# A change to a kernel

A Trainium2 kernel in raw Bass. Each change is traced through the code before it is run; then its result is given, and at the end why.

## The inputs

From the reference program:

~~~python
kernel_name = 'mk_decoder_preln_d1_seqx_r8_4970b2'
~~~

The reference program's inputs, by name, type and shape:

~~~text
x: float32 [4, 256, 256]
ctx_1024: float32 [4, 256, 128]
L0_attn_Wq: float32 [2048, 256]
L0_attn_Wk: float32 [512, 256]
L0_attn_Wv: float32 [512, 256]
L0_attn_Wo: float32 [256, 2048]
L0_xattn_in_proj_w: float32 [256, 128]
L0_xattn_conv_w: float32 [256, 4]
L0_xattn_conv_b: float32 [256]
L0_xattn_x_proj_w: float32 [40, 256]
L0_xattn_dt_proj_w: float32 [256, 8]
L0_xattn_dt_proj_b: float32 [256]
L0_xattn_A_log: float32 [256, 16]
L0_xattn_D: float32 [256]
L0_ffn_wq_gate: int32 [704, 256]
L0_ffn_s_gate: float32 [704]
L0_ffn_wq_up: int32 [704, 256]
L0_ffn_s_up: float32 [704]
L0_ffn_wq_down: int32 [256, 704]
L0_ffn_s_down: float32 [256]
~~~

## The kernel

This version passes the check below. Parts that the changes do not touch are left out, as marked.

~~~python
from contextlib import ExitStack
import numpy as np
import concourse.bass as bass
from concourse import mybir
F32 = mybir.dt.float32
BF16 = mybir.dt.bfloat16
I32 = mybir.dt.int32
ALU = mybir.AluOpType
ACT = mybir.ActivationFunctionType
AX = mybir.AxisListType
P = 128
B, S, HID = 4, 256, 256
H, KVH, HD = 32, 8, 64
GRP = H // KVH
TB = S // P
KT = HID // P
UNITS = B * KVH
ROT = (GRP + 1) * HD
QKC = ROT + HD
GC = (GRP + 2) * HD
NS = 16
DM = 128
DI = 256
EB = DI // P
DC = 4
DR = 8
XR = DR + 2 * NS
L = B * S
# ... lines 29 to 34 left out
LAG = 4
LAST_SCANS = [1, 2, 2, 2, 2, 2, 1, 0]
NPAR = DC + 3 + NS
def decoder_layer(nc, x, ctx_t, wqkv_t, wo_t, cos_t, sin_t, inproj_t, ssm_par, xproj_t, dtproj_t,
                  wgate_t, wup_t, wdown_t, s_gate, s_up, s_down, bc_scratch, out):
    ctx = ExitStack()
    with ctx:
        def sb(name, shape, dt=F32):
            return ctx.enter_context(nc.sbuf_tensor(name, shape, dt))
        def sem(name):
            return ctx.enter_context(nc.semaphore(name))
# ... lines 46 to 53 left out
        cos_s = sb("cos_s", [P, TB, ROT])
        sin_s = sb("sin_s", [P, TB, ROT])
# ... lines 56 to 71 left out
        mask0 = sb("mask0", [P, GRP * P], BF16)
        mask1 = sb("mask1", [P, 2 * S], BF16)
        ropec = sb("ropec", [P, TB, ROT])
        ropes = sb("ropes", [P, TB, ROT])
        qkn = sb("qkn", [P, 2, TB, QKC])
        qkt = sb("qkt", [P, 2, 3, S])
        vv = sb("vv", [P, 4, TB, HD])
        nmax = sb("nmax", [P, 2, 2 * GRP])
        rsum = sb("rsum", [P, 2, 2 * GRP])
        rinv = sb("rinv", [P, 2, 2 * GRP])
        prob0 = sb("prob0", [P, 2, GRP, P])
        prob1 = sb("prob1", [P, 2, GRP, S])
        pt = sb("pt", [P, 3, 4 * P])
        attn_t = sb("attn_t", [P, H // 2, S])
        par = sb("par", [P, EB, NPAR])
        a_neg = sb("a_neg", [P, EB, NS])
        a_exp = sb("a_exp", [P, EB, NS])
        inproj = sb("inproj", [P, DI])
        xproj = sb("xproj", [P, EB, XR])
        dtproj = sb("dtproj", [DR, DI])
        delta = sb("delta", [P, EB, L])
        du = sb("du", [P, EB, L])
        y = sb("y", [P, EB, L])
        decay = sb("decay", [P, 2, L])
        state = sb("state", [P, 2, L])
        bc = sb("bc", [P, 2, 2, L])
        ctxs = bc[:, 0, 0, :]
        u_s = bc[:, 1, :, :]
        conv_in = attn_t[:].rearrange("p a s -> p (a s)")[:, 0:EB * B * (S + DC - 1)].rearrange(
            "p (e b s) -> p e b s", e=EB, b=B)
        xdbl = attn_t[:].rearrange("p a s -> p (a s)")[0:XR, 3 * L:4 * L]
        flat_n = qkn[:].rearrange("p r t n -> p (r t n)")
# ... lines 104 to 108 left out
        gate = ropec[:].rearrange("p t n -> p (t n)")[:, 0:2 * S].rearrange("p (r s) -> p r s", r=2)
        hid_t = prob1[:].rearrange("p a b s -> p (a b s)")[:, 0:HT * S].rearrange(
            "p (h s) -> p h s", h=HT)
        ps_s = ctx.enter_context(nc.psum_tensor("ps_s", [P, 3, 512], F32))
        ps_r = ctx.enter_context(nc.psum_tensor("ps_r", [P, 2, 512], F32))
        ps_p = ctx.enter_context(nc.psum_tensor("ps_p", [P, 2, 512], F32))
        ps_o = ctx.enter_context(nc.psum_tensor("ps_o", [P, 512], F32))
        x_in, ssm_in, wqkv_in, tab_in, wo_in, ffn_in = (
            sem(n) for n in ("x_in", "ssm_in", "wqkv_in", "tab_in", "wo_in", "ffn_in"))
        wqkv_in2, ctx_in, par_in = sem("wqkv_in2"), sem("ctx_in"), sem("par_in")
        bc_out, bc_in0, bc_in1, out_done = (sem(n) for n in ("bc_out", "bc_in0", "bc_in1", "out_done"))
        bc_in = [bc_in0, bc_in1]
        consts = sem("consts")
        ln_stat, ln_rstd, ln_x = sem("ln_stat"), sem("ln_rstd"), sem("ln_x")
        xt_ps, xt_sb, xt_ready = sem("xt_ps"), sem("xt_sb"), sem("xt_ready")
        v_chain, p_chain = sem("v_chain"), sem("p_chain")
        inp_ps, inp_sb, u_done = sem("inp_ps"), sem("inp_sb"), sem("u_done")
        conv_done0, conv_done1 = sem("conv_done0"), sem("conv_done1")
        xdbl_ps, xdbl_sb, dt_ps, dt_v = sem("xdbl_ps"), sem("xdbl_sb"), sem("dt_ps"), sem("dt_v")
        sp_e, sp_w, sp_l, a_done = sem("sp_e"), sem("sp_w"), sem("sp_l"), sem("a_done")
        sp_c = sem("sp_c")
        ssm_ready = sem("ssm_ready")
        proj_done = sem("proj_done")
        qkt_done = sem("qkt_done")
        score_done = sem("score_done")
        even_done = sem("even_done")
        pt_done = sem("pt_done")
        pv_done = sem("pv_done")
        wo_done = sem("wo_done")
        rope_mul = sem("rope_mul")
        v_copied = sem("v_copied")
        nmax_done = sem("nmax_done")
        rinv_done = sem("rinv_done")
        pt_dve = sem("pt_dve")
        pt_act = sem("pt_act")
        qkt_copied = sem("qkt_copied")
        exp_done = sem("exp_done")
        attn_copied = sem("attn_copied")
        rope_add = sem("rope_add")
        norm_done = sem("norm_done")
        decay_done = sem("decay_done")
        decay_free = sem("decay_free")
        drive_done = sem("drive_done")
        hc_done = sem("hc_done")
        state_free = sem("state_free")
# ... lines 154 to 163 left out
        LAST = B - 1
        def scans(b, g):
            if g < 0:
                return [(b, g - LAG)]
            if isinstance(b, int) and b == LAST:
                at = sum(LAST_SCANS[:g]) - LAG
                return [(b, at + i) for i in range(LAST_SCANS[g])]
            return [(b, g - LAG)] if not isinstance(b, int) or b * KVH + g >= LAG else []
        mulof = lambda v, k: k * v
        block = ctx.enter_context(nc.Block())
        @block.sync
        def _(sp):
            sp.dma_start(xs[:], x.rearrange("(t p) n -> p t n", p=P)).then_inc(x_in, 16)
            sp.dma_start(xproj[:], xproj_t.rearrange("(e p) n -> p e n", p=P)).then_inc(ssm_in, 16)
            sp.dma_start(dtproj[:], dtproj_t).then_inc(ssm_in, 16)
# ... lines 179 to 183 left out
            sp.wait_ge(xdbl_sb, 2)
            sp.dma_start(bc_scratch, xdbl[DR:XR, :]).then_inc(bc_out, 16)
            sp.wait_ge(bc_out, 16)
# ... lines 187 to 206 left out
            sp.wait_ge(ssm_ready, 5)
            load_bc(1)
            with sp.Fori(0, NS // 2 - 1) as j:
                for k in range(2):
                    sp.wait_ge(hc_done, j * 4 + 2 * k + 2)
# ... lines 212 to 215 left out
            with sp.Fori(0, B) as b:
# ... lines 217 to 221 left out
        def _(pool):
            pool.sem_inc(norm_done, 1)
            nc.gpsimd.memset(half[:], -0.5).then_inc(consts, 1)
            nc.gpsimd.memset(eps[:], EPS).then_inc(consts, 1)
            nc.gpsimd.memset(ident[:], 0.0).then_inc(consts, 1)
            nc.gpsimd.memset(ident_b[:], 0.0).then_inc(consts, 1)
            nc.gpsimd.memset(mask0[:], 0.0).then_inc(consts, 1)
            nc.gpsimd.memset(mask1[:], 0.0).then_inc(consts, 1)
            nc.gpsimd.memset(conv_in[:, :, :, 0:DC - 1], 0.0).then_inc(consts, 1)
            pool.wait_ge(consts, 7)
            for m in (ident, ident_b):
                nc.gpsimd.affine_select(out=m[:], in_=m[:], compare_op=ALU.not_equal, fill=1.0, base=0,
                                        pattern=[[-1, P]], channel_multiplier=1).then_inc(consts, 1)
            m0 = mask0[:].rearrange("p (h k) -> p h k", h=GRP)
            m1 = mask1[:].rearrange("p (h t k) -> p h t k", h=2, t=TB)[:, :, 1, :]
            nc.gpsimd.affine_select(out=m0, in_=m0, compare_op=ALU.is_ge, fill=MASKED, base=0,
                                    pattern=[[0, GRP], [-1, P]], channel_multiplier=1).then_inc(consts, 1)
            nc.gpsimd.affine_select(out=m1, in_=m1, compare_op=ALU.is_ge,
                                    fill=MASKED, base=0, pattern=[[0, 2], [-1, P]],
                                    channel_multiplier=1).then_inc(consts, 1)
            pool.wait_ge(ln_stat, B * TB)
# ... lines 243 to 248 stand in the diff
            pool.wait_ge(inp_sb, 2 * EB)
            nc.gpsimd.tensor_scalar(acc, conv_in[:, 1, :, 0:S], par[:, 1, 0:1], par[:, 1, DC:DC + 1],
                                    ALU.mult, ALU.add).then_inc(conv_done1, 1)
            for j in range(1, DC):
                if j > 1:
                    pool.wait_ge(conv_done1, 2 * j - 1)
                nc.gpsimd.tensor_scalar(tap, conv_in[:, 1, :, j:j + S], par[:, 1, j:j + 1], 1.0,
# ... lines 256 to 294 stand in the diff
                pool.wait_ge(st1_done, hi * TB)
                nc.gpsimd.tensor_scalar(r, mv1[:, lo * TB:hi * TB, 1], EPS, 1.0, ALU.add, ALU.mult
                                        ).then_inc(p_chain, 1)
                pool.wait_ge(p_chain, step)
                nc.gpsimd.tensor_tensor(r, r, half[:, lo * TB:hi * TB], ALU.pow).then_inc(r1_done, 1)
            def batch(b, first, last):
                for g in range(KVH):
                    if not (last and g + 2 >= KVH):
                        add_rope(b, g + 2)
                    if not (first and g == 0):
                        for v in scans(b, g - 1):
                            add_y(*v)
                    if not (last and g + 1 >= KVH):
                        normalise(b, g + 1)
                    if last and g == 2:
                        x1_rstd(0, LAST, 2)
            batch(0, True, False)
            with pool.Fori(1, LAST) as b:
                batch(b, False, False)
            batch(LAST, False, True)
            def ffn_rstd(b):
                pool.wait_ge(st2_done, mulof(b, TB) + TB)
                nc.gpsimd.tensor_tensor(rstd2[:], mv2[:, :, 1], eps[:], ALU.add).then_inc(p_chain, 1)
                pool.wait_ge(p_chain, b + (4 if not isinstance(b, int) else 3))
                nc.gpsimd.tensor_tensor(rstd2[:], rstd2[:], half[:, 0:TB], ALU.pow).then_inc(r2_done, 1)
            ffn_rstd(0)
            x1_rstd(LAST, B, 4)
            with pool.Fori(1, B) as b:
                ffn_rstd(b)
        @block.scalar
        def _(act):
            def copy_qkt(b, g):
                u = mulof(b, KVH) + g
                slot = g - 2
                for t in range(TB):
                    act.wait_ge(qkt_done, u * 2 + t + 1)
                    bank = (5 * slot + 3 + t) % 2
                    nc.scalar.activation(qkt[:, g % 2, :, t * P:(t + 1) * P],
                                         ps_r[:, bank, 0:3 * P].rearrange("p (k s) -> p k s", k=3), ACT.Copy
                                         ).then_inc(qkt_copied, 1)
            def exps(b, g, part):
                u = mulof(b, KVH) + g
                act.wait_ge(nmax_done, u * 3 + 3 - part)
                r = g % 2
                for k in range(GRP if part == 0 else 2):
                    if part == 0:
                        o, i, c = prob0[:, r, k, :], ps_s[:, 0, k * P:(k + 1) * P], k
                    else:
                        c = GRP + 2 * (part - 1) + k
                        o, i = prob1[:, r, c - GRP, :], ps_s[:, part, k * S:(k + 1) * S]
                    nc.scalar.activation(o, i, ACT.Exp, bias=nmax[:, r, c:c + 1],
                                         accum_out=rsum[:, r, c:c + 1]).then_inc(exp_done, 1)
            def copy_pt(b, g, fill):
                u = mulof(b, KVH) + g
                act.wait_ge(pt_done, u * 3 + fill + 1)
                nc.scalar.activation(pt[:, fill, :], ps_r[:, (5 * g + fill) % 2, :], ACT.Copy
                                     ).then_inc(pt_act, 1)
            def copy_attn(b, g):
                u = mulof(b, KVH) + g
                act.wait_ge(pv_done, u + 1)
                if g == 0 and not (isinstance(b, int) and b == 0):
                    act.wait_ge(wo_done, b + 1)
                nc.scalar.activation(attn_t[:, 2 * g:2 * g + 2, :],
                                     ps_o[:].rearrange("p (k s) -> p k s", k=2), ACT.Copy
                                     ).then_inc(attn_copied, 1)
            def decays(b, g):
                u = mulof(b, KVH) + g
                n = b * (KVH // 2) + g // 2
                act.wait_ge(decay_free, u + 1)
                nc.scalar.activation(
                    decay[:, g % 2, :].rearrange("p (b s) -> p b s", b=B)[:, :, 1:],
                    delta[:, g % 2, :].rearrange("p (b s) -> p b s", b=B)[:, :, 1:],
                    ACT.Exp, scale=a_neg[:, g % 2, bass.ds(n, 1)]).then_inc(decay_done, 1)
            nc.scalar.dma_start(inproj[:], inproj_t).then_inc(ctx_in, 16)
            nc.scalar.dma_start(ctxs, ctx_t).then_inc(ctx_in, 16)
            nc.scalar.dma_start(par[:], ssm_par.rearrange("(e p) n -> p e n", p=P)).then_inc(par_in, 16)
            act.sem_inc(pt_act, 1)
            act.sem_inc(attn_copied, 1)
            act.wait_ge(consts, 7)
            for i in range(2 * EB):
                e, h = divmod(i, 2)
                act.wait_ge(inp_ps, i + 1)
                src = ps_s[:, i, :] if i < 3 else ps_o[:]
                nc.scalar.activation(conv_in[:, e, 2 * h:2 * h + 2, DC - 1:],
                                     src.rearrange("p (b s) -> p b s", b=2), ACT.Copy).then_inc(inp_sb, 1)
            for i in range(B):
                act.wait_ge(xt_ps, i + 1)
# ... lines 382 to 413 stand in the diff
                    nxt = not (last and g + 1 >= KVH)
                    if nxt:
                        exps(b, g + 1, 2)
                    copy_pt(b, g, 2)
                    if nxt:
                        exps(b, g + 1, 1)
                        exps(b, g + 1, 0)
# ... lines 421 to 427 stand in the diff
                            decays(*v)
                        if g == KVH - 2:
                            act.wait_ge(r1_done, 2)
                            silu_z(0)
                    elif not first or g + 1 >= LAG:
                        decays(b, g + 1 - LAG)
            def silu_z(b):
                if not (isinstance(b, int) and b == 0):
                    act.wait_ge(gz_done, b)
                for t in range(TB):
                    nc.scalar.activation(sz[:, t, :], x1[:, bass.ds(b * TB + t, 1), :], ACT.Silu,
                                         bias=nmr1[:, bass.ds(b * TB + t, 1)],
                                         scale=rstd1[:, bass.ds(b * TB + t, 1)]).then_inc(sz_done, 1)
            def copy_x2t(b):
                act.wait_ge(x2t_ps, b + 1)
                nc.scalar.activation(xh2_t, ps_r[:, 1, :].rearrange("p (k s) -> p k s", k=KT),
                                     ACT.Copy).then_inc(x2t_sb, 1)
            def gates(b):
                for i in range(HT):
                    act.wait_ge(gu_ps, b * HT + i + 1)
                    if not (isinstance(b, int) and b == 0 and i < 2):
                        act.wait_ge(hid_done, b * HT + i - 1)
                    m = HP[i]
                    nc.scalar.activation(gate[0:m, i % 2, :], ps_s[0:m, i % 3, 0:S], ACT.Silu,
                                         scale=sgu[0:m, 0, i:i + 1]).then_inc(gate_done, 1)
# ... lines 453 to 458 left out
            batch(0, True, False)
            with act.Fori(1, LAST) as b:
                batch(b, False, False)
            batch(LAST, False, True)
# ... lines 463 to 466 left out
            with act.Fori(1, LAST) as b:
                ffn(b, False)
            ffn(LAST, True)
        @block.vector
        def _(dve):
            chain = [0]
            def then(ins):
                chain[0] += 1
                ins.then_inc(v_chain, 1)
                dve.wait_ge(v_chain, chain[0])
            dve.sem_inc(pt_dve, 1)
            dve.sem_inc(x1_done, 1)
            dve.wait_ge(x_in, 16)
            for i in range(B * TB):
                nc.vector.bn_stats(stats[:, i, :], xs[:, i, :]).then_inc(v_chain, 1)
            chain[0] += B * TB
            dve.wait_ge(v_chain, chain[0])
            for i in range(B * TB):
                nc.vector.bn_aggr(mv[:, i, :], stats[:, i, :]).then_inc(ln_stat, 1)
            dve.wait_ge(ln_rstd, 1)
            dve.wait_ge(ln_stat, B * TB)
            for i in range(B * TB):
                nc.vector.tensor_scalar(x1[:, i, :], xs[:, i, :], mv[:, i, 0:1], rstd[:, i:i + 1],
                                        ALU.subtract, ALU.mult).then_inc(ln_x, 1)
            dve.wait_ge(xt_sb, 1)
            nc.vector.tensor_copy(xt[:], xt_all[:, :, 0:S]).then_inc(xt_ready, 1)
            def rope(b, g):
                u = mulof(b, KVH) + g
                for t in range(TB):
                    dve.wait_ge(proj_done, u * 2 + t + 1)
                    if not (isinstance(b, int) and 8 * b + g < 1):
                        dve.wait_ge(rope_add, u * 4 - 2 * (TB - 1 - t))
                    q = ps_p[:, t, 0:ROT]
                    nc.vector.tensor_tensor(ropec[:, t, :], q, cos_s[:, t, :], ALU.mult).then_inc(rope_mul, 1)
                    swapped = q.rearrange("p (h two d) -> p h two d", two=2, d=HD // 2)[:, :, ::-1, :]
                    nc.vector.tensor_tensor(
                        ropes[:, t, :].rearrange("p (h two d) -> p h two d", two=2, d=HD // 2), swapped,
                        sin_s[:, t, :].rearrange("p (h two d) -> p h two d", two=2, d=HD // 2),
                        ALU.mult).then_inc(rope_mul, 1)
                    nc.vector.tensor_copy(vv[:, g % 4, t, :], ps_p[:, t, ROT:GC]).then_inc(v_copied, 1)
            def negmax(b, g):
                u = mulof(b, KVH) + g
                for part in (2, 1, 0):
                    dve.wait_ge(score_done, u * 3 + 3 - part)
                    k, c = (GRP, 0) if part == 0 else (2, GRP + 2 * (part - 1))
                    nc.vector.tensor_reduce(nmax[:, g % 2, c:c + k],
                                            ps_s[:, part, :].rearrange("p (k s) -> p k s", k=k),
                                            AX.X, ALU.max, negate=True).then_inc(nmax_done, 1)
            def reciprocals(b, g):
                u = mulof(b, KVH) + g
                dve.wait_ge(exp_done, u * 8 + 8)
                if not (isinstance(b, int) and 8 * b + g < 2):
                    dve.wait_ge(norm_done, u * 8 - 7)
                nc.vector.reciprocal(rinv[:, g % 2, :], rsum[:, g % 2, :]).then_inc(rinv_done, 1)
# ... lines 521 to 523 left out
            nc.vector.tensor_scalar(acc, conv_in[:, 0, :, 0:S], par[:, 0, 0:1], par[:, 0, DC:DC + 1],
                                    ALU.mult, ALU.add).then_inc(conv_done0, 1)
            for j in range(1, DC):
                dve.wait_ge(conv_done0, j)
                nc.vector.scalar_tensor_tensor(acc, conv_in[:, 0, :, j:j + S], par[:, 0, j:j + 1], acc,
                                               ALU.mult, ALU.add).then_inc(conv_done0, 1)
            dve.wait_ge(tab_in, 32)
# ... lines 531 to 556 stand in the diff
                    then(nc.vector.scalar_tensor_tensor(delta[:, e, :], delta[:, e, :], 0.0, y[:, e, :],
                                                        ALU.max, ALU.add))
                    dve.wait_ge(u_done, e + 1)
                    nc.vector.tensor_tensor(du[:, e, :], delta[:, e, :], u_s[:, e, :], ALU.mult
                                            ).then_inc(ssm_ready, 1)
                    nc.vector.tensor_scalar(y[:, e, :], u_s[:, e, :], par[:, e, DC + 2:DC + 3], None, ALU.mult
                                            ).then_inc(ssm_ready, 1)
                    nc.vector.memset(decay[:, e, :].rearrange("p (b s) -> p b s", b=B)[:, :, 0:1], 0.0
                                     ).then_inc(decay_free, 1)
            def drive(b, g):
                u = mulof(b, KVH) + g
                n = b * (KVH // 2) + g // 2
                r = (g // 2) % 2
                dve.wait_ge(bc_in[r], (b * 2 + g // 4 + 1) * 32)
                dve.wait_ge(state_free, u + 1)
                nc.vector.tensor_tensor(state[:, g % 2, :], du[:, g % 2, :], bc[:, r, 0, :], ALU.mult
                                        ).then_inc(drive_done, 1)
            def scan(b, g):
                u = mulof(b, KVH) + g
                dve.wait_ge(drive_done, u + 1)
                dve.wait_ge(decay_done, u + 1)
                nc.vector.tensor_tensor_scan(state[:, g % 2, :], decay[:, g % 2, :], state[:, g % 2, :], 0.0,
                                             ALU.mult, ALU.add).then_inc(decay_free, 1)
            def times_c(b, g):
                u = mulof(b, KVH) + g
                dve.wait_ge(decay_free, u + 3)
                nc.vector.tensor_tensor(state[:, g % 2, :], state[:, g % 2, :],
                                        bc[:, (g // 2) % 2, 1, :], ALU.mult).then_inc(hc_done, 1)
            def copy_pt(b, g):
                u = mulof(b, KVH) + g
                dve.wait_ge(pt_done, u * 3 + 2)
                nc.vector.tensor_copy(pt[:, 1, :], ps_r[:, (5 * g + 1) % 2, :]).then_inc(pt_dve, 1)
# ... lines 589 to 591 left out
            def add_attention(b):
                dve.wait_ge(wo_done, b + 2)
                nc.vector.tensor_tensor(x1[:, bass.ds(b * TB, TB), :],
                                        ps_o[:].rearrange("p (t n) -> p t n", t=TB),
                                        xs[:, bass.ds(b * TB, TB), :], ALU.add).then_inc(x1_done, 1)
            def dequantise():
                dve.wait_ge(ffn_in, 16 * 9)
                nc.vector.tensor_scalar(wgu, wgu_i[:], ZERO_POINT, None, ALU.subtract).then_inc(wq_done, 1)
                for i in range(HT):
                    m = HP[i]
                    nc.vector.scalar_tensor_tensor(wdn[0:m, i, :], wdn_i[0:m, i, :], ZERO_POINT,
                                                   sdn[0:m, :], ALU.subtract, ALU.mult).then_inc(wq_done, 1)
# ... lines 604 to 611 left out
            def x1_nmr(lo, hi, step):
                dve.wait_ge(r1_done, step)
                nc.vector.scalar_tensor_tensor(nmr1[:, lo * TB:hi * TB], mv1[:, lo * TB:hi * TB, 0], -1.0,
                                               rstd1[:, lo * TB:hi * TB], ALU.mult, ALU.mult
                                               ).then_inc(r1_done, 1)
            def batch(b, first, last):
                for g in range(KVH):
                    if g == 5 and not last:
                        next_x(b)
                    if not (last and g + 2 >= KVH):
                        rope(b, g + 2)
                    if g == 0 and not first:
                        add_attention(b - 1)
                    if not (last and g + 1 >= KVH):
                        negmax(b, g + 1)
                    copy_pt(b, g)
                    units = scans(b, g)
                    if units:
                        drive(*units[0])
                        scan(*units[0])
                    if not (last and g + 1 >= KVH):
                        reciprocals(b, g + 1)
                    if units:
                        times_c(*units[0])
                    for v in units[1:]:
# ... lines 637 to 643 stand in the diff
                    if last and g == 3:
                        x1_nmr(0, LAST, 1)
                    if last and g == KVH - 2:
                        dequantise()
            dve.wait_ge(xt_sb, B)
            batch(0, True, False)
            with dve.Fori(1, LAST) as b:
                batch(b, False, False)
            batch(LAST, False, True)
            dve.wait_ge(state_free, UNITS + 2)
            def gate_z(b):
                dve.wait_ge(sz_done, b * TB + TB)
                if not (isinstance(b, int) and b == 0):
                    dve.wait_ge(gt_ps, b)
                nc.vector.tensor_tensor(gz, y[:, :, bass.ds(b * S, S)], sz, ALU.mult).then_inc(gz_done, 1)
            def norm_x2(b):
                dve.wait_ge(gt_ps, b + 1)
                nc.vector.tensor_tensor(xs[:, bass.ds(b * TB, TB), :],
                                        ps_r[:, 0, :].rearrange("p (t n) -> p t n", t=TB),
                                        x1[:, bass.ds(b * TB, TB), :], ALU.add).then_inc(x2_done, 1)
# ... lines 664 to 674 left out
                for t in range(TB):
                    nc.vector.tensor_scalar(xh2[:, t, :], xs[:, bass.ds(b * TB + t, 1), :], mv2[:, t, 0:1],
                                            rstd2[:, t:t + 1], ALU.subtract, ALU.mult).then_inc(xh2_done, 1)
            def hidden(b):
                for i in range(HT):
                    m = HP[i]
                    dve.wait_ge(gate_done, b * HT + i + 1)
                    if i == 0 and not (isinstance(b, int) and b == 0):
                        dve.wait_ge(dn_ps, b * TB)
                    nc.vector.scalar_tensor_tensor(hid_t[0:m, i, :], ps_s[0:m, i % 3, S:2 * S],
                                                   sgu[0:m, 1, i:i + 1], gate[0:m, i % 2, :],
                                                   ALU.mult, ALU.mult).then_inc(hid_done, 1)
            def result(b):
                dve.wait_ge(dn_ps, b * TB + TB)
                nc.vector.tensor_tensor(x1[:, bass.ds(b * TB, TB), :], ps_p[:, :, 0:HID],
                                        xs[:, bass.ds(b * TB, TB), :], ALU.add).then_inc(res_done, 1)
# ... lines 691 to 699 left out
            add_attention(LAST)
            x1_stats(LAST, B)
            x1_nmr(LAST, B, 3)
            ffn(0, False)
            with dve.Fori(1, LAST) as b:
                ffn(b, False)
            ffn(LAST, True)
        @block.tensor
        def _(pe):
            pe.sem_inc(wo_done, 1)
            pe.wait_ge(consts, 11)
            def transpose_x(i):
# ... lines 712 to 714 left out
                for k in range(KT):
                    for t in range(TB):
                        last = nc.tensor.transpose(ps_r[:, i % 2, k * S + t * P:k * S + (t + 1) * P],
# ... lines 718 to 720 left out
            for i in range(2 * EB):
# ... lines 722 to 727 left out
            def project(b, g):
# ... lines 729 to 732 left out
                for t in range(TB):
                    if not (isinstance(b, int) and 8 * b + g < 1):
                        pe.wait_ge(rope_mul, u * 4 - 2 * (TB - 1 - t))
                        pe.wait_ge(v_copied, u * 2 - (TB - 1 - t))
# ... lines 737 to 740 left out
            def transpose_qk(b, g):
                u = mulof(b, KVH) + g
                slot = g - 2
                for t in range(TB):
                    pe.wait_ge(rope_add, u * 4 + 2 * (t + 1))
                    bank = (5 * slot + 3 + t) % 2
                    if t == 0:
                        if isinstance(b, int) and b == 0 and g == 0:
                            pe.wait_ge(xt_sb, B)
                        else:
                            pe.wait_ge(qkt_copied, u * 2)
# ... lines 752 to 755 left out
                    for k in range(3):
                        last = nc.tensor.transpose(ps_r[:, bank, k * P:(k + 1) * P],
                                                   qkn[:, g % 2, t, k * P:(k + 1) * P], ident[:])
                    last.then_inc(qkt_done, 1)
            def scores(b, g):
                u = mulof(b, KVH) + g
                r = g % 2
                pe.wait_ge(qkt_copied, u * 2 + 2)
                first = isinstance(b, int) and 8 * b + g < 1
                def dot(bank, col, h, t, keys, **kw):
                    lo = (h % 2) * HD
                    return nc.tensor.matmul(ps_s[:, bank, col:col + keys],
                                            qkt[lo:lo + HD, r, h // 2, t * P:(t + 1) * P],
                                            qkt[lo:lo + HD, r, 2, 0:keys], start=False, **kw)
                if first:
                    pe.wait_ge(inp_sb, 2 * EB)
# ... lines 772 to 785 left out
            def transpose_p(b, g, qk_before):
                u = mulof(b, KVH) + g
                r = g % 2
                pe.wait_ge(norm_done, u * 8 + 9)
                for fill in range(3):
# ... lines 791 to 793 left out
                    elif qk_before:
                        pe.wait_ge(qkt_copied, u * 2 + 3 + fill)
                    elif fill == 0:
# ... lines 797 to 799 left out
                    for k in range(4):
                        if fill < 2:
                            h = 2 * fill + k // 2
                            src = prob0[:, r, h, :] if k % 2 == 0 else prob1[:, r, place[h], 0:P]
                        else:
                            src = prob1[:, r, place[k], P:S]
                        last = nc.tensor.transpose(ps_r[:, bank, k * P:(k + 1) * P], src, ident[:])
                    last.then_inc(pt_done, 1)
            def values(b, g):
                u = mulof(b, KVH) + g
                if not (isinstance(b, int) and 8 * b + g < 1):
# ... lines 811 to 813 left out
                pe.wait_ge(v_copied, u * 2 + 2)
                pe.wait_ge(pt_act, u * 2 + 3)
                pe.wait_ge(pt_dve, u + 2)
                for pair in range(GRP // 2):
                    for part in range(2):
                        for odd in range(2):
                            o = ps_o[odd * HD:(odd + 1) * HD, :]
                            if part == 0:
# ... lines 822 to 833 left out
                        last = nc.tensor.matmul(ps_o[:, t * HID:(t + 1) * HID], attn_t[:, k, t * P:(t + 1) * P],
                                                wo[:, k, :], start=(k == 0), stop=(k == H // 2 - 1))
                last.then_inc(wo_done, 1)
            pe.wait_ge(wqkv_in, 16)
            project(0, 0)
# ... lines 839 to 866 stand in the diff
                    transpose_p(b, g, not (last and g + 1 >= KVH))
# ... lines 868 to 873 stand in the diff
                    transpose_gz(0)
                out_project(b)
            def transpose_gz(b):
                pe.wait_ge(gz_done, b + 1)
                if isinstance(b, int) and b == 0:
# ... lines 879 to 882 left out
                for lt in range(TB):
                    for et in range(EB):
                        last = nc.tensor.transpose(ps_r[:, 0, lt * HID + et * P:lt * HID + (et + 1) * P],
                                                   gz[:, et, lt * P:(lt + 1) * P], ident[:])
                last.then_inc(gt_ps, 1)
            def transpose_x2(b):
                pe.wait_ge(xh2_done, b * TB + TB)
                if not (isinstance(b, int) and b == 0):
                    pe.wait_ge(x2t_sb, b)
                for k in range(KT):
                    for t in range(TB):
                        last = nc.tensor.transpose(ps_r[:, 1, k * S + t * P:k * S + (t + 1) * P],
                                                   xh2[:, t, k * P:(k + 1) * P], ident[:])
                last.then_inc(x2t_ps, 1)
            def gate_up(b):
                pe.wait_ge(x2t_sb, b + 1)
                for i in range(HT):
                    m = HP[i]
                    if not (isinstance(b, int) and b == 0 and i < 3):
# ... lines 902 to 908 left out
            def down(b):
                pe.wait_ge(hid_done, b * HT + HT)
                if not (isinstance(b, int) and b == 0):
                    pe.wait_ge(res_done, b)
                for t in range(TB):
                    for i in range(HT):
                        m = HP[i]
                        last = nc.tensor.matmul(ps_p[:, t, 0:HID], hid_t[0:m, i, t * P:(t + 1) * P],
                                                wdn[0:m, i, :], start=(i == 0), stop=(i == HT - 1))
                    last.then_inc(dn_ps, 1)
            def ffn(b, last):
                if not last:
                    transpose_gz(b + 1)
                gate_up(b)
# ... lines 923 to 931 stand in the diff
            with pe.Fori(1, LAST) as b:
                ffn(b, False)
            ffn(LAST, True)
def kernel(x, ctx_1024, L0_attn_Wq, L0_attn_Wk, L0_attn_Wv, L0_attn_Wo, L0_xattn_in_proj_w, L0_xattn_conv_w,
# ... lines 936 to 940 left out
    inv = (1.0 / (10000.0 ** (np.arange(0, HD, 2, dtype=np.float32) / np.float32(HD)))).astype(np.float32)
    freq = np.arange(S, dtype=np.float32)[:, None] * inv[None, :]
    cos, sin = np.cos(freq), np.sin(freq)
    scale = np.repeat(np.array([HD ** -0.5] * GRP + [1.0], np.float32), HD)
    cos_t = (np.tile(cos, (1, 2 * (GRP + 1))) * scale).astype(np.float32)
    sin_t = (np.tile(np.concatenate([-sin, sin], 1), (1, GRP + 1)) * scale).astype(np.float32)
# ... lines 947 to 976 left out
~~~

## The check

Each version is built for the chip and then run in the instruction-level simulator with its race detector on. The run must end, and the outputs must be finite and agree with the reference within bounds. A version can fail by a data race, a semaphore race, a deadlock, NaN or inf, wrong values, a read of memory that it has not written, or a refusal by the build. The simulator fills memory that was never written with NaN and refuses most reads of bytes that still belong to an earlier tile.

## Change 1, to the kernel above

~~~diff
--- before.py
+++ after.py
@@ -243,6 +243,38 @@
             nc.gpsimd.tensor_scalar(rstd[:], mv[:, :, 1], EPS, 1.0, ALU.add, ALU.mult).then_inc(p_chain, 1)
             pool.wait_ge(p_chain, 1)
             nc.gpsimd.tensor_tensor(rstd[:], rstd[:], half[:], ALU.pow).then_inc(ln_rstd, 1)
+            pool.sem_inc(state_free, 2)
+            def add_rope(b, g):
+                u = mulof(b, KVH) + g
+                for t in range(TB):
+                    pool.wait_ge(rope_mul, u * 4 + 2 * (t + 1))
+                    if t == 0 and not (isinstance(b, int) and 8 * b + g < 2):
+                        pool.wait_ge(qkt_done, u * 2 - 2)
+                    o = qkn[:, g % 2, t, :]
+                    nc.gpsimd.tensor_tensor(o[:, 0:ROT], ropec[:, t, :], ropes[:, t, :], ALU.add
+                                            ).then_inc(rope_add, 1)
+                    nc.gpsimd.tensor_tensor(o[:, ROT:QKC], ropec[:, t, ROT - HD:], ropes[:, t, ROT - HD:],
+                                            ALU.add).then_inc(rope_add, 1)
+            def normalise(b, g):
+                u = mulof(b, KVH) + g
+                pool.wait_ge(consts, 11)
+                pool.wait_ge(rinv_done, u + 1)
+                for h in range(GRP):
+                    nc.gpsimd.tensor_scalar(prob0[:, g % 2, h, :], prob0[:, g % 2, h, :],
+                                            rinv[:, g % 2, h:h + 1], 1.0, ALU.mult, ALU.mult
+                                            ).then_inc(norm_done, 1)
+                for h in range(GRP):
+                    nc.gpsimd.tensor_scalar(prob1[:, g % 2, h, :], prob1[:, g % 2, h, :],
+                                            rinv[:, g % 2, GRP + h:GRP + h + 1], 1.0, ALU.mult, ALU.mult
+                                            ).then_inc(norm_done, 1)
+            def add_y(b, g):
+                u = mulof(b, KVH) + g
+                pool.wait_ge(hc_done, u + 1)
+                pool.wait_ge(state_free, u + 1)
+                nc.gpsimd.tensor_tensor(y[:, g % 2, :], y[:, g % 2, :], state[:, g % 2, :], ALU.add
+                                        ).then_inc(state_free, 1)
+            add_rope(0, 0)
+            add_rope(0, 1)
             by_batch = lambda v: v.rearrange("p (b s) -> p b s", b=B)
             acc, tap = by_batch(du[:, 1, :]), by_batch(y[:, 1, :])
             pool.wait_ge(par_in, 16)
@@ -256,39 +288,6 @@
                                         ALU.mult, ALU.mult).then_inc(conv_done1, 1)
                 pool.wait_ge(conv_done1, 2 * j)
                 nc.gpsimd.tensor_tensor(acc, acc, tap, ALU.add).then_inc(conv_done1, 1)
-            nc.gpsimd.memset(rsum[:], 0.0).then_inc(state_free, 1)
-            nc.gpsimd.memset(rinv[:], 0.0).then_inc(state_free, 1)
-            def add_rope(b, g):
-                u = mulof(b, KVH) + g
-                for t in range(TB):
-                    pool.wait_ge(rope_mul, u * 4 + 2 * (t + 1))
-                    if t == 0 and not (isinstance(b, int) and 8 * b + g < 2):
-                        pool.wait_ge(qkt_done, u * 2 - 2)
-                    o = qkn[:, g % 2, t, :]
-                    nc.gpsimd.tensor_tensor(o[:, 0:ROT], ropec[:, t, :], ropes[:, t, :], ALU.add
-                                            ).then_inc(rope_add, 1)
-                    nc.gpsimd.tensor_tensor(o[:, ROT:QKC], ropec[:, t, ROT - HD:], ropes[:, t, ROT - HD:],
-                                            ALU.add).then_inc(rope_add, 1)
-            def normalise(b, g):
-                u = mulof(b, KVH) + g
-                pool.wait_ge(consts, 11)
-                pool.wait_ge(rinv_done, u + 1)
-                for h in range(GRP):
-                    nc.gpsimd.tensor_scalar(prob0[:, g % 2, h, :], prob0[:, g % 2, h, :],
-                                            rinv[:, g % 2, h:h + 1], 1.0, ALU.mult, ALU.mult
-                                            ).then_inc(norm_done, 1)
-                for h in range(GRP):
-                    nc.gpsimd.tensor_scalar(prob1[:, g % 2, h, :], prob1[:, g % 2, h, :],
-                                            rinv[:, g % 2, GRP + h:GRP + h + 1], 1.0, ALU.mult, ALU.mult
-                                            ).then_inc(norm_done, 1)
-            def add_y(b, g):
-                u = mulof(b, KVH) + g
-                pool.wait_ge(hc_done, u + 1)
-                pool.wait_ge(state_free, u + 1)
-                nc.gpsimd.tensor_tensor(y[:, g % 2, :], y[:, g % 2, :], state[:, g % 2, :], ALU.add
-                                        ).then_inc(state_free, 1)
-            add_rope(0, 0)
-            add_rope(0, 1)
             normalise(0, 0)
             def x1_rstd(lo, hi, step):
                 r = rstd1[:, lo * TB:hi * TB]
@@ -382,32 +381,34 @@
                 nc.scalar.activation(xt_all[:, :, i * S:(i + 1) * S],
                                      (ps_r[:, i % 2, :]).rearrange("p (k s) -> p k s", k=KT), ACT.Copy
                                      ).then_inc(xt_sb, 1)
+            copy_qkt(0, 0)
+            copy_qkt(0, 1)
+            for part in (2, 1, 0):
+                exps(0, 0, part)
+            nc.scalar.activation(a_exp[:], par[:, :, DC + 3:], ACT.Exp).then_inc(a_done, 1)
             for e, (done, n) in enumerate(((conv_done0, DC), (conv_done1, 2 * DC - 1))):
                 act.wait_ge(done, n)
                 nc.scalar.activation(u_s[:, e, :], du[:, e, :], ACT.Silu).then_inc(u_done, 1)
-            copy_qkt(0, 0)
-            copy_qkt(0, 1)
-            for i in range(2):
-                act.wait_ge(xdbl_ps, i + 1)
-                nc.scalar.activation(xdbl[:, i * 512:(i + 1) * 512], ps_p[0:XR, i, :], ACT.Copy
-                                     ).then_inc(xdbl_sb, 1)
-            for part in (2, 1, 0):
-                exps(0, 0, part)
-            nc.scalar.activation(a_exp[:], par[:, :, DC + 3:], ACT.Exp).then_inc(a_done, 1)
             def prepare_scan(g):
-                for e in range(EB):
-                    if g == 0:
-                        act.wait_ge(dt_v, 2 * (e + 1))
-                        nc.scalar.activation(decay[:, e, :], delta[:, e, :], ACT.Abs).then_inc(sp_e, 1)
-                        act.wait_ge(sp_e, 2 * e + 1)
-                        nc.scalar.activation(decay[:, e, :], decay[:, e, :], ACT.Exp, scale=-1.0
-                                             ).then_inc(sp_e, 1)
-                    elif g == 1:
-                        act.wait_ge(sp_w, e + 1)
-                        nc.scalar.activation(y[:, e, :], state[:, e, :], ACT.Ln).then_inc(sp_l, 1)
-                if g == LAG - 1:
+                if g == 0:
+                    for i in range(2):
+                        act.wait_ge(xdbl_ps, i + 1)
+                        nc.scalar.activation(xdbl[:, i * 512:(i + 1) * 512], ps_p[0:XR, i, :], ACT.Copy
+                                             ).then_inc(xdbl_sb, 1)
+                if g in (1, 2):
+                    e = g - 1
+                    act.wait_ge(dt_v, 2 * (e + 1))
+                    nc.scalar.activation(decay[:, e, :], delta[:, e, :], ACT.Abs).then_inc(sp_e, 1)
+                    act.wait_ge(sp_e, 2 * e + 1)
+                    nc.scalar.activation(decay[:, e, :], decay[:, e, :], ACT.Exp, scale=-1.0).then_inc(sp_e, 1)
+                if g in (2, 3):
+                    e = g - 2
+                    act.wait_ge(sp_w, e + 1)
+                    nc.scalar.activation(y[:, e, :], state[:, e, :], ACT.Ln).then_inc(sp_l, 1)
+                if g == 3:
+                    act.wait_ge(ssm_ready, 3)
+                if g == 4:
                     act.wait_ge(ssm_ready, 5)
-            act.wait_ge(bc_out, 16)
             def batch(b, first, last):
                 for g in range(KVH):
                     copy_pt(b, g, 0)
@@ -421,7 +422,7 @@
                     if not (last and g + 2 >= KVH):
                         copy_qkt(b, g + 2)
                     copy_attn(b, g)
-                    if first and g < LAG:
+                    if first:
                         prepare_scan(g)
                     if last:
                         for v in scans(b, g + 1) if g + 1 < KVH else []:
@@ -531,26 +532,26 @@
             rope(0, 0)
             rope(0, 1)
             negmax(0, 0)
-            for e in range(EB):
-                for h in range(2):
-                    dve.wait_ge(dt_ps, 2 * e + h + 1)
-                    nc.vector.tensor_scalar(delta[:, e, h * 512:(h + 1) * 512], ps_r[:, h, :],
-                                            par[:, e, DC + 1:DC + 2], None, ALU.add).then_inc(dt_v, 1)
             reciprocals(0, 0)
             def prepare_scan(g):
                 if g == 1:
                     dve.wait_ge(a_done, 1)
                     nc.vector.tensor_scalar(a_neg[:], a_exp[:], -1.0, None, ALU.mult).then_inc(ssm_ready, 1)
-                    for e in range(EB):
-                        dve.wait_ge(sp_e, 2 * (e + 1))
-                        nc.vector.tensor_scalar(state[:, e, :], decay[:, e, :], 1.0, None, ALU.add
-                                                ).then_inc(sp_w, 1)
-                    for e in range(EB):
-                        dve.wait_ge(sp_w, e + 1)
-                        nc.vector.scalar_tensor_tensor(decay[:, e, :], state[:, e, :], 1.0, decay[:, e, :],
-                                                       ALU.subtract, ALU.subtract).then_inc(sp_c, 1)
-                if g >= 2:
+                if g in (1, 2):
+                    e = g - 1
+                    for h in range(2):
+                        dve.wait_ge(dt_ps, 2 * e + h + 1)
+                        nc.vector.tensor_scalar(delta[:, e, h * 512:(h + 1) * 512], ps_p[:, h, :],
+                                                par[:, e, DC + 1:DC + 2], None, ALU.add).then_inc(dt_v, 1)
+                if g in (2, 3):
                     e = g - 2
+                    dve.wait_ge(sp_e, 2 * (e + 1))
+                    nc.vector.tensor_scalar(state[:, e, :], decay[:, e, :], 1.0, None, ALU.add).then_inc(sp_w, 1)
+                    dve.wait_ge(sp_w, e + 1)
+                    nc.vector.scalar_tensor_tensor(decay[:, e, :], state[:, e, :], 1.0, decay[:, e, :],
+                                                   ALU.subtract, ALU.subtract).then_inc(sp_c, 1)
+                if g in (3, 4):
+                    e = g - 3
                     dve.wait_ge(sp_c, e + 1)
                     dve.wait_ge(sp_l, e + 1)
                     then(nc.vector.tensor_tensor(y[:, e, :], y[:, e, :], decay[:, e, :], ALU.subtract))
@@ -637,7 +638,7 @@
                         drive(*v)
                         scan(*v)
                         times_c(*v)
-                    if first and g < LAG:
+                    if first:
                         prepare_scan(g)
                     if last and g == 1:
                         x1_stats(0, LAST)
@@ -839,28 +840,31 @@
             project(0, 1)
             transpose_qk(0, 0)
             transpose_qk(0, 1)
-            pe.wait_ge(ssm_in, 32)
-            pe.wait_ge(u_done, EB)
-            pe.wait_ge(rope_mul, 8)
-            pe.wait_ge(v_copied, 4)
-            for h in range(2):
-                for e in range(EB):
-                    last = nc.tensor.matmul(ps_p[0:XR, h, :], xproj[:, e, :], u_s[:, e, h * 512:(h + 1) * 512],
-                                            start=(e == 0), stop=(e == EB - 1))
-                last.then_inc(xdbl_ps, 1)
             scores(0, 0)
-            pe.wait_ge(xdbl_sb, 2)
-            pe.wait_ge(qkt_copied, 4)
-            for e in range(EB):
-                for h in range(2):
-                    if e == 1:
-                        pe.wait_ge(dt_v, h + 1)
-                    nc.tensor.matmul(ps_r[:, h, :], dtproj[:, e * P:(e + 1) * P], xdbl[0:DR, h * 512:(h + 1) * 512],
-                                     start=True, stop=True).then_inc(dt_ps, 1)
             pe.wait_ge(wqkv_in2, 16)
-            pe.wait_ge(dt_v, 2 * EB)
             project(0, 2)
-            def batch(b, last):
+            def prepare_scan(g):
+                if g < 3:
+                    pe.wait_ge(rope_mul, 4 * (g + 3))
+                    pe.wait_ge(v_copied, 2 * (g + 3))
+                if g == 0:
+                    pe.wait_ge(ssm_in, 32)
+                    pe.wait_ge(u_done, EB)
+                    for h in range(2):
+                        for e in range(EB):
+                            last = nc.tensor.matmul(ps_p[0:XR, h, :], xproj[:, e, :],
+                                                    u_s[:, e, h * 512:(h + 1) * 512],
+                                                    start=(e == 0), stop=(e == EB - 1))
+                        last.then_inc(xdbl_ps, 1)
+                    pe.wait_ge(xdbl_sb, 2)
+                if g in (1, 2):
+                    e = g - 1
+                    for h in range(2):
+                        nc.tensor.matmul(ps_p[:, h, :], dtproj[:, e * P:(e + 1) * P],
+                                         xdbl[0:DR, h * 512:(h + 1) * 512], start=True, stop=True
+                                         ).then_inc(dt_ps, 1)
+                    pe.wait_ge(dt_v, 2 * (e + 1))
+            def batch(b, first, last):
                 for g in range(KVH):
                     if not (last and g + 1 >= KVH):
                         scores(b, g + 1)
@@ -868,6 +872,8 @@
                     values(b, g)
                     if not (last and g + 2 >= KVH):
                         transpose_qk(b, g + 2)
+                    if first:
+                        prepare_scan(g)
                     if not (last and g + 3 >= KVH):
                         project(b, g + 3)
                 if last:
@@ -923,9 +929,10 @@
                 down(b)
                 if not last:
                     transpose_x2(b + 1)
-            with pe.Fori(0, LAST) as b:
-                batch(b, False)
-            batch(LAST, True)
+            batch(0, True, False)
+            with pe.Fori(1, LAST) as b:
+                batch(b, False, False)
+            batch(LAST, False, True)
             pe.wait_ge(wq_done, 1 + HT)
             transpose_x2(0)
             ffn(0, False)
~~~

### Trace

1. Hunks in order.
 - Pool: `pool.sem_inc(state_free, 2)` replaces two memsets (`rsum`, `rinv`) that gave the same count. `add_rope`, `normalise` and `add_y` move up, and `add_rope(0, 0)` and `add_rope(0, 1)` now come before the conv.
 - ACT preamble: `copy_qkt`, `exps(0, 0, ...)` and `a_exp` precede `u_done`. The xdbl copies, softplus work and waits on `ssm_ready` spread over g = 0..4, and `act.wait_ge(bc_out, 16)` goes.
 - ACT and DVE batch: the guard `first and g < LAG` becomes `first`.
 - DVE: delta, softplus and du/y work shift by group, and dt now comes from `ps_p`, not `ps_r`.
 - PE: xdbl and dt matmuls move into batch 0 through `prepare_scan`, in `ps_p`. `batch` gains `first`, and the loop runs 1..LAST after a static batch 0.

2. Pool memsets. Are `rsum` and `rinv` written before use? `accum_out=rsum[:, r, c:c + 1]` in `exps` covers all 8 columns (c = 0..3, then 4..7), and `reciprocal(rinv[:, g % 2, :], rsum[:, g % 2, :])` waits `exp_done` 8. Every column has a writer before its reader. `state_free` still starts at 2, and `drive(0,0)` needs 1.

3. Pool order. `add_rope(0,0)` waits `rope_mul` 2 and 4, from DVE `rope(0,0)`. On DVE that rope follows its own half of the conv and `tab_in`, neither of which needs Pool's conv. `add_rope(0,1)` waits 6 and 8, and DVE `rope(0,1)` waits `rope_add` 2 and 4, given by `add_rope(0,0)`. No cycle appears there. Conv then runs on Pool, and `normalise(0,0)` follows it.

4. PE and `ps_p`. At g = 0, `prepare_scan(0)` waits `rope_mul` 12 and `v_copied` 6. Unit 2 gives exactly those: 4 per unit and 2 per unit, three units (0, 1, 2), after `project(0, 2)`. So the xdbl matmuls overwrite banks whose reads have ended. `pe.wait_ge(xdbl_sb, 2)` holds `project(0, 3)` until ACT has read both banks. At g = 1 the wait is 16 and 8, which is unit 3; the dt matmuls follow, and `dt_v` 2 holds `project(0, 4)`. At g = 2 it is 20 and 10, then `dt_v` 4. The banks are ordered at each handover.

5. Can g = 0 stall? PE needs `u_done` 2. ACT gives it in the preamble after `conv_done0` 4 and `conv_done1` 7. DVE makes 1 + 3 = 4; Pool makes 1 + 2·3 = 7. ACT's earlier `copy_qkt(0,1)` and `exps(0,0)` need `transpose_qk`, `scores(0,0)` and `negmax(0,0)`, all before PE's batch. `xdbl_sb` comes from ACT at the end of its g = 0; before that ACT needs `copy_qkt(0,2)` and `copy_attn(0,0)`, which PE issues before `prepare_scan(0)`. That passes.

6. g = 1 to g = 3, by hand.
 - DVE g = 1: `a_neg` gives `ssm_ready` 1, and delta e = 0 gives `dt_v` 2. ACT g = 1 then does Abs and Exp, `sp_e` 2.
 - DVE g = 2: delta e = 1 gives `dt_v` 4; `sp_e` 2 is there; `sp_w` 1, `sp_c` 1. ACT g = 2 gives `sp_e` 4, then Ln e = 0 after `sp_w` 1, `sp_l` 1.
 - DVE g = 3: `sp_e` 4, `sp_w` 2, `sp_c` 2; then e = 0 with `sp_c` 1 and `sp_l` 1: du (`ssm_ready` 2), y (`ssm_ready` 3), and the memset of `decay[:, 0]` column 0, which gives `decay_free` 1.
 - ACT g = 3: Ln e = 1 after `sp_w` 2, then `ssm_ready` 3, then `decays(0, 0)` (since g + 1 = 4 >= LAG), which waits `decay_free` 1.
 These three groups proceed.

7. The removed `bc_out` wait. `xdbl` is `attn_t` flat 3072..4095, which is rows 12..15. `copy_attn(0, 6)` writes rows 12 and 13. Could it overtake the store to `bc_scratch`? At ACT g = 5, `decays(0, 2)` waits `decay_free` 3. If that third count is a scan's, `drive(0, 0)` came before with its wait on `bc_in[0]` 32; the loading lines are left out, but `sp.wait_ge(bc_out, 16)` precedes them in the SP stream. This depends on which instruction supplies the third count, so the `decay_free` counts need following.

8. DVE at g = 4, in program order. `rope(0, 6)`, `negmax(0, 5)`, `copy_pt(0, 4)`, then `units = scans(0, 4)`. With 0·8 + 4 >= LAG = 4, this is `[(0, 0)]`.
 - `drive(0, 0)` reads `du[:, 0]`, ready since g = 3, and waits `bc_in[0]` 32 and `state_free` 1.
 - `scan(0, 0)` waits `drive_done` 1 and `decay_done` 1 (from ACT g = 3), and adds one to `decay_free`: 1 + 1 = 2.
 - `reciprocals(0, 5)`.
 - `times_c(0, 0)` issues `dve.wait_ge(decay_free, u + 3)`, so 3.
 
9. Who can supply the third count? The printed increments of `decay_free` are the two memsets in DVE `prepare_scan` and the scans. The memset for e = 1 now belongs to `if g in (3, 4): e = g - 3`, so g = 4. In `batch`, `if first: prepare_scan(g)` stands after `times_c(*units[0])` in the same DVE stream. The next scan, `scan(0, 1)`, belongs to g = 5. Both are behind the blocked wait on the one engine that would issue them.

10. Does another engine add to it? ACT only waits on it in `decays`; no printed Pool, PE or SP line increments it. The constant fits this: before the change both memsets ran at g = 2 and g = 3, giving 2, and `scan(0,0)` gave 3, precisely what `times_c(0,0)` asks. Now it stands at 2. The left-out DVE lines cannot be read, but the old count leaves no spare increment: one extra would have let `times_c(0,0)` pass without its own scan.

11. What stops with it. ACT at g = 4 waits `ssm_ready` 5, but e = 1 of DVE has not run, so it holds 3. SP waits `ssm_ready` 5 for `load_bc(1)`. Pool's `add_y(0, 0)` waits `hc_done` 1. PE soon lacks `rope`, `negmax` and `exps` results. Nothing outside DVE can release `decay_free`.

12. Remaining places. PE's loop split keeps b = 0..3 in order, and `b` is passed as an int only for the static batches. New operands are legal: DVE reads `ps_p` with SBUF scalars, the dt matmul output is 512 fp32, one bank. Step 7's overwrite is never reached, since ACT stops at g = 4.

13. Weighing. The stall in steps 8 to 10 depends on no timing: the wait for 3 precedes, in one in-order stream, the instruction that would raise 2 to 3. No earlier race was found in the prints. The forecast is a deadlock in batch 0, group 4, at `times_c(0, 0)`.

Verdict before the run: it deadlocks (chance of passing: 3 in 100).

### Result

The version failed with a data race.

~~~text
RaceCondition: Single-core race (core 0)
READ(du) without proper synchronization with prior op WRITE(du) which is DVE instruction #101, but this READ is only synchronized with DVE instructions through #100.
Prior Instruction I-1913 : DVE TensorTensor wait:S[u_done]>=1 out=[dt.float32@du_set:[[2048, 128], [1, 1024]]] in=[dt.float32@delta_set:[[2048, 128], [1, 1024]], dt.float32@bc_set+2048:[[4096, 128], [1, 1024]]] op=AluOpType.mult  update:S[ssm_ready]++1
Current Instruction I-1936 : DVE TensorTensor wait:S[state_free]>=1 out=[dt.float32@state_set:[[2048, 128], [1, 1024]]] in=[dt.float32@du_set:[[2048, 128], [1, 1024]], dt.float32@bc_set:[[4096, 128], [1, 1024]]] op=AluOpType.mult  update:S[drive_done]++1
~~~

## Trying a fix

The message names two DVE instructions. I-1913 writes `du` for e = 0 at g = 3; I-1936 is `drive(0, 0)` at g = 4. The write is DVE #101, the read is synchronised only through #100. Nothing on DVE waits on `ssm_ready`. Before the change, e = 1 also ran ahead of `drive(0, 0)`, and its `then` waits on `v_chain` covered the earlier write. `if g in (3, 4): e = g - 3`, called after the units, puts e = 1 behind that read. The same misplacement gives the deadlock of steps 8 to 10: `decay_free` is 1 + 1 = 2 where `times_c(0, 0)` asks 3. A repair can supply both a covering wait and the second memset. Running e = 1 just before `drive(0, 0)` does; a lone wait on `ssm_ready` would leave the deadlock.

~~~diff
--- before.py
+++ after.py
@@ -627,4 +627,6 @@
                         negmax(b, g + 1)
                     copy_pt(b, g)
+                    if first and g == LAG:
+                        prepare_scan(g)
                     units = scans(b, g)
                     if units:
@@ -639,5 +641,5 @@
                         scan(*v)
                         times_c(*v)
-                    if first:
+                    if first and g != LAG:
                         prepare_scan(g)
                     if last and g == 1:
~~~

The e = 1 waits need only `sp_c` 2 and `sp_l` 2, from g = 3, so no cycle forms. Its `v_chain` waits cover the e = 0 write, and its memset raises `decay_free` to 2 before `scan(0, 0)` makes 3. ACT gets `ssm_ready` 5 at g = 4, and the `bc_out` ordering of step 7 then holds through `decays(0, 2)`. The risk is a later fault that batch 0 hid, in left-out waits now built with static `b`; it looks small. Chance of passing: 87 in 100.

The patched version passed the check.

The run shows neither a race nor a hang; it does not test the two hunks apart, and the patched version was not run on a chip. The patch cures the fault for the check. In program order e = 1 now precedes `drive(0, 0)` and `reciprocals(0, 5)`. "Nothing on DVE waits on `ssm_ready`" holds for printed lines only. The e = 1 waits are not "only" two: `dve.wait_ge(u_done, e + 1)` is a third, met earlier.

## Why change 1 failed

The deciding rule, from the message: order in one DVE queue is not synchronisation. A read needs an explicit drain, or a wait that covers the write: a wait on the write or on a later compute instruction of that queue, directly or through another engine. Before the change the e = 1 `then(...)` waits at g = 3 were one such cover.

The second fault's rule: a wait is never met when the increment it lacks comes later in its own in-order stream.

The Trainium skill's VectorE page says a same-engine read-after-write is unsafe without a semaphore, but measured one intervening DVE op as enough. Several intervene here, so for this pair likely only the checker objects; not run.

On a chip. Only the checker objects to the `du` pair; by the code and the pages no harm to the result on a chip follows from that pair (not run), the hang of steps 8 to 10 left aside.

The trace in hindsight. Step 8 went wrong: "reads `du[:, 0]`, ready since g = 3". It took program order on DVE for completion and named no wait. Listing DVE's waits after the du multiply would have shown it: the printed waits in `rope(0, 6)`, `negmax(0, 5)`, `copy_pt(0, 4)` and `drive(0, 0)`, none raised by du or by anything behind it. Step 6 counts `ssm_ready` 3, but among the printed lines ACT alone waits for that count. Step 13's "No earlier race was found" rests on the same gap.

The hang of steps 8 to 10 holds by the counts of the printed lines, but it stands after the drive in the same stream, so the race is met first; the hang itself was not run.

To carry over. When same-engine work on DVE is regrouped, list for each later read of a moved write the semaphore wait that covers that write; a chained wait on a later instruction may have been the only cover. Do this before following a hang further down the same stream.
